# A change to a kernel

A Trainium2 kernel in raw Bass. Each change is traced through the code before it is run; then its result is given, and at the end why.

## The inputs

From the reference program:

~~~python
kernel_name = 'mk_recurrent_d1_jaxref_r4_f577cb'
_drawn_inputs = setup_inputs
def setup_inputs(seed: int=0):
    np.random.seed(seed)
    _w = jnp.asarray
    def _L0_attn_setup():
        import jax, jax.numpy as jnp
        import numpy as np
        NUM_HEADS = 16
        key = jax.random.key(seed)
        ks = jax.random.split(key, 5)
        B, S, H = (2, 512, 256)
        scale = 0.02
        return {'x': jax.random.normal(ks[0], (B, S, H), dtype=jnp.float32), 'w_qkv': jax.random.normal(ks[1], (H, 3 * H), dtype=jnp.float32) * scale, 'b_qkv': jax.random.normal(ks[2], (3 * H,), dtype=jnp.float32) * scale, 'w_out': jax.random.normal(ks[3], (H, H), dtype=jnp.float32) * scale, 'b_out': jax.random.normal(ks[4], (H,), dtype=jnp.float32) * scale}
    _L0_attn_in = _L0_attn_setup()
    def _L0_ffn_setup():
        import jax, jax.numpy as jnp
        import numpy as np
        import math
        D_IN = 256
        FEATURES = (1024, 1024, 256)
        BATCH, SEQ = (8, 512)
        def _conn_dense(kernel_bool, x):
            w = jnp.where(kernel_bool, jnp.float32(1.0), jnp.float32(-1.0))
            return x @ w
        key = jax.random.key(seed)
        kx, kk0, kk1, kk2 = jax.random.split(key, 4)
        x = jax.random.normal(kx, (BATCH, SEQ, D_IN), dtype=jnp.float32)
        k0 = jax.random.randint(kk0, (2 * D_IN, FEATURES[0]), 0, 2).astype(jnp.bool_)
        k1 = jax.random.randint(kk1, (FEATURES[0], FEATURES[1]), 0, 2).astype(jnp.bool_)
        k2 = jax.random.randint(kk2, (FEATURES[1], FEATURES[2]), 0, 2).astype(jnp.bool_)
        s0 = jnp.asarray(1.0 / math.sqrt(2 * D_IN), dtype=jnp.float32)
        s1 = jnp.asarray(1.0 / math.sqrt(FEATURES[0]), dtype=jnp.float32)
        s2 = jnp.asarray(1.0 / math.sqrt(FEATURES[1]), dtype=jnp.float32)
        return {'x': x, 'k0': k0, 'k1': k1, 'k2': k2, 's0': s0, 's1': s1, 's2': s2}
    _L0_ffn_in = _L0_ffn_setup()
    _d = {'L0_attn_x': _L0_attn_in['x'], 'L0_attn_w_qkv': _L0_attn_in['w_qkv'], 'L0_attn_b_qkv': _L0_attn_in['b_qkv'], 'L0_attn_w_out': _L0_attn_in['w_out'], 'L0_attn_b_out': _L0_attn_in['b_out'], 'L0_ffn_k0': _L0_ffn_in['k0'], 'L0_ffn_k1': _L0_ffn_in['k1'], 'L0_ffn_k2': _L0_ffn_in['k2'], 'L0_ffn_s0': _L0_ffn_in['s0'], 'L0_ffn_s1': _L0_ffn_in['s1'], 'L0_ffn_s2': _L0_ffn_in['s2']}
    _x0 = _d['L0_attn_x']
    _d['L0_attn_x'] = jax.random.normal(jax.random.fold_in(jax.random.key(seed), 1), (4, 2048, 256), dtype=_x0.dtype)
    del _x0
    return _d
def setup_inputs(seed=0):
    import zlib
    import numpy as np
    out = dict(_drawn_inputs(seed))
    spreads = {}
    factors = {'L0_attn_w_qkv': 6.412,
     'L0_attn_b_qkv': 6.394,
     'L0_attn_w_out': 4.859,
     'L0_attn_b_out': 5.461}
    for name, (base, spread) in spreads.items():
        noise = np.random.default_rng([zlib.crc32(name.encode()), seed]).standard_normal(out[name].shape)
        drawn = base * np.exp(spread * noise) if base else spread * noise
        out[name] = jnp.asarray(drawn.astype(out[name].dtype))
    for name, factor in factors.items():
        out[name] = (out[name] * factor).astype(out[name].dtype)
    return out
~~~

## The kernel

This version passes the check below. Parts that the changes do not touch are left out, as marked.

~~~python
from contextlib import ExitStack
import numpy as np
import concourse.bass as bass
from concourse import mybir
F32 = mybir.dt.float32
F32R = mybir.dt.float32r
U8 = mybir.dt.uint8
ALU = mybir.AluOpType
ACT = mybir.ActivationFunctionType
AX_X = mybir.AxisListType.X
P = 128
B, S, H = 4, 2048, 256
HEADS, HD = 16, 16
EPS = 1e-5
F0 = 1024
CHUNK = 512
TT = CHUNK // P
NCHUNK = B * S // CHUNK
CPB = S // CHUNK
KH = H // P
KF = F0 // P
GH = 4
NG = HEADS // GH
GROUPS = B * NG
GW = GH * HD
VW = 32
DMA = 16
HI, LO = 0, 1
SPLIT = 2
Q_PARTS = (HI, HI, LO)
K_PARTS = (HI, LO, HI)
PARTS = len(Q_PARTS)
DEPTH = HD * PARTS
DEPTH_MAX = DEPTH + SPLIT
HALF = P // 2
HALVES = 2
PAIRS = GH // HALVES
PIECE = 256
PIECES = B * S // PIECE
PPC = CHUNK // PIECE
# ... lines 41 to 46 stand in the diff
    def __init__(self, nc):
        self.qk = nc.dram_tensor("qk_parts", [2, B, CPB, H, SPLIT, CHUNK], F32, kind="Internal").ap()
        self.v = nc.dram_tensor("v_plain", [NCHUNK, P, TT, H], F32, kind="Internal").ap()
        self.xT = nc.dram_tensor("xn_T", [NCHUNK, P, KH, CHUNK], F32, kind="Internal").ap()
        self.gate = nc.dram_tensor("gate", [NCHUNK, P, TT, H], F32, kind="Internal").ap()
        self.oT = nc.dram_tensor("heads_T", [NCHUNK, H, CHUNK], F32, kind="Internal").ap()
        self.sums = nc.dram_tensor("sums", [NCHUNK, HEADS, CHUNK], F32, kind="Internal").ap()
        self.inv = nc.dram_tensor("inv_sums", [NCHUNK, HEADS, CHUNK], F32, kind="Internal").ap()
class Kept:
    def __init__(self, nc, ctx):
        def sb(name, shape, dt=F32):
            return ctx.enter_context(nc.sbuf_tensor("k_" + name, shape, dt))
        self.identity = sb("identity", [P, P])
        self.mask = sb("mask", [P, CHUNK])
        self.w0 = sb("w0", [P, KH, F0], F32R)
        self.w1 = sb("w1", [P, KF, F0], F32R)
        self.w2 = sb("w2", [P, KF, H], F32R)
        self.sign = sb("sign", [P, 2])
# ... lines 65 to 72 stand in the diff
            return ctx.enter_context(nc.sbuf_tensor("a_" + name, shape, dt))
        def pb(name, shape):
            return ctx.enter_context(nc.psum_tensor("a_" + name, shape, F32))
        def sem(name):
            return ctx.enter_context(nc.semaphore("a_" + name))
# ... lines 78 to 83 left out
        negative = sb("negative", [P, 2])
# ... lines 85 to 91 stand in the diff
        var = sb("var", [P, TT])
        std = sb("std", [P, TT])
        inv = sb("inv", [P, TT])
        newton = sb("newton", [P, TT])
        rstd = sb("rstd", [P, TT])
        xT = [sb(f"xT{n}", [P, KH, CHUNK]) for n in range(2)]
        xT_hi = [sb(f"xT_hi{n}", [P, KH, CHUNK], F32R) for n in range(2)]
        xT_lo = [sb(f"xT_lo{n}", [P, KH, CHUNK], F32R) for n in range(2)]
        qk_parts = [sb(f"qk_parts{n}", [P, 2 * KH, SPLIT, CHUNK], F32R) for n in range(2)]
        v_out = [sb(f"v_out{n}", [P, TT, H]) for n in range(2)]
        qk_ps = pb("qk_ps", [P, 2 * KH, CHUNK])
        v_ps = pb("v_ps", [P, VU, 2, H])
        turned = pb("turned", [P, KH, CHUNK])
        consts = sem("consts")
        scales_loaded, biases_loaded = sem("scales_loaded"), sem("biases_loaded")
        wqkv_loaded = sem("wqkv_loaded")
# ... lines 108 to 114 stand in the diff
        waited = sem("waited")
        ln_stat, ln_aggr, ln_step = sem("ln_stat"), sem("ln_aggr"), sem("ln_step")
        var_ready, std_ready = sem("var_ready"), sem("std_ready")
# ... lines 118 to 124 stand in the diff
        qk_stored = [sem(f"qk_stored{n}") for n in range(2)]
        v_stored = [sem(f"v_stored{n}") for n in range(2)]
        xT_stored = [sem(f"xT_stored{n}") for n in range(2)]
# ... lines 128 to 143 stand in the diff
            load_x(1, 1)
            sp.dma_start(k0s[:], k0.rearrange("(a k p) f -> p (a k) f", a=2, p=P)
                         .rearrange("p (a k) f -> p a k f", a=2)).then_inc(k0_loaded, DMA)
# ... lines 147 to 155 stand in the diff
            def chunk(i, half, par, left):
                b, c = i // CPB, i % CPB
# ... lines 158 to 175 stand in the diff
                sp.wait_ge(xT_stored[par], (NCHUNK // 2 + 1) * DMA)
        @block.gpsimd
        def _(pool):
            pool.memset(kept.identity[:], 0.0).then_inc(consts, 1)
# ... lines 180 to 205 stand in the diff
            pool.wait_ge(blank, K_SLOTS + CPB + 1)
            pool.memset(kept.vst[:, :, :, :, HD:HD + 1], 1.0).then_inc(blank, 1)
            pool.affine_select(out=kept.mask[:, 0:P], in_=kept.mask[:, 0:P], pattern=[[1, P]], compare_op=ALU.is_ge,
                               fill=-3.0e38, base=0, channel_multiplier=-1).then_inc(blank, 1)
        @block.tensor
# ... lines 211 to 216 stand in the diff
                                          kept.identity[:])
                    mm.then_inc(turned_ready, 1)
            products = [(k, w, part) for k in range(KH)
                        for w, part in ((wqkv_hi, xT_hi), (wqkv_hi, xT_lo), (wqkv_lo, xT_hi))]
            def chunk(i, half, par, left):
                pe.wait_ge(xT_low, (i + 1) * KH)
                for m in range(2 * KH):
                    pe.wait_ge(qk_low, i * 2 * KH + m + 1)
                    for n, (k, w, part) in enumerate(products):
                        mm = pe.matmul(qk_ps[:, m], w[:, k, m * P:(m + 1) * P], part[par][:, k, :],
                                       start=(n == 0), stop=(n == len(products) - 1))
                    mm.then_inc(qk_ready, 1)
                if left:
                    turn(i + 1, 1 - par)
                for u in range(VU):
                    pe.wait_ge(v_done, i * VU + u + 1)
                    for t in range(2):
                        at = (2 * u + t) * P
                        for n, (k, w, part) in enumerate(products):
                            mm = pe.matmul(v_ps[:, u, t], part[par][:, k, at:at + P], w[:, k, 2 * H:3 * H],
                                           start=(n == 0), stop=(n == len(products) - 1))
                    mm.then_inc(v_ready, 1)
# ... lines 239 to 245 stand in the diff
            act.dma_start(scales[:, 1:2], s1.partition_broadcast(P)).then_inc(scales_loaded, DMA)
            act.dma_start(scales[:, 2:3], s2.partition_broadcast(P)).then_inc(scales_loaded, DMA)
            with nc.allow_non_contiguous_dma(reason="one bias per partition"):
                act.dma_start(bqk[:], b_qkv[0:2 * H].rearrange("(k p) -> p k", p=P)).then_inc(biases_loaded, DMA)
            for par in range(2):
                act.sem_inc(qk_stored[par], QK_STORES * DMA)
                act.sem_inc(v_stored[par], DMA)
                act.sem_inc(xT_stored[par], DMA)
# ... lines 254 to 265 stand in the diff
                    act.wait_ge(qk_ready, i * 2 * KH + m + 1)
                    act.activation(qk_parts[par][:, m, HI, :], qk_ps[:, m], ACT.Identity,
                                   bias=bqk[:, m:m + 1]).then_inc(qk_high, 1)
# ... lines 269 to 287 stand in the diff
            def statistics(j, half, par, tokens):
                if tokens[0] == 0:
                    dve.wait_ge(x_loaded[par], (half + 1) * DMA)
# ... lines 291 to 321 left out
            def chunk(i, half, par, left):
                def low(m):
                    dve.wait_ge(qk_high, i * 2 * KH + m + 1)
                    dve.scalar_tensor_tensor(qk_parts[par][:, m, LO, :], qk_ps[:, m], bqk[:, m:m + 1],
                                             qk_parts[par][:, m, HI, :].bitcast(F32), ALU.add, ALU.subtract
                                             ).then_inc(qk_low, 1)
                ahead = left > 1
                low(0)
                if ahead:
                    statistics(i + 2, half + 1, par, (0, 1))
                low(1)
                if ahead:
                    statistics(i + 2, half + 1, par, (2, 3))
                low(2)
                if ahead:
                    variance(i + 2)
                low(3)
                if ahead:
                    deviation(i + 2)
                if left:
# ... lines 342 to 347 stand in the diff
                if j == 1:
                    split_x(0, 0)
# ... lines 350 to 363 left out
            dve.tensor_tensor(kept.gate_scale[:, 2:3], kept.gate_scale[:, 0:1], kept.gate_scale[:, 1:2],
                              ALU.mult).then_inc(signs, 1)
            dve.wait_ge(signs, 5)
            dve.tensor_scalar(kept.gate_scale[:, 2:3], kept.gate_scale[:, 2:3], scales[:, 2:3], 4.0, ALU.mult,
# ... lines 368 to 374 stand in the diff
SIG_PARTS = 8
PV_LAG, M_LEAD = 2, 21
LEAD, CATCH_UP = 14, 40
# ... lines 378 to 391 left out
STEPS = len(main_steps())
# ... lines 393 to 399 left out
def attention_events():
    steps, units = main_steps(), max_units()
    out = []
    for n in range(GROUPS):
        base = n * STEPS
        for s, (c, kb, cols, start, stop) in enumerate(steps):
# ... lines 406 to 414 left out
        for u, (pair, ib, kc, k0) in enumerate(units):
# ... lines 416 to 421 left out
        for at, c, what in ((-32, 3, "load_q"), (-31, 3, "load_k"), (-26, 2, "load_q"), (-25, 2, "load_k"),
                            (-14, 1, "load_q"), (-4, 1, "load_k"), (0, 0, "load_q"), (1, 0, "load_k"),
# ... lines 424 to 429 stand in the diff
def pieces_in_order():
    per = PPC * CPB
    last = [PPC * c + k for c in reversed(range(NCHUNK - CPB, NCHUNK)) for k in range(PPC)]
    return list(range(PIECES - per)) + last
def network_events():
# ... lines 435 to 437 left out
    for k in range(PIECES):
        if k == 0:
            spans += [("L0", 0, q, 0, 8) for q in range(USES)]
        spans += [("L1", k, q, lo, hi) for q in range(USES) for lo, hi in ((0, 11), (11, 22), (22, 32))]
# ... lines 442 to 448 stand in the diff
        t, place = places[at * len(places) // len(spans)]
# ... lines 450 to 454 left out
        if end:
            use += 1
            if kind == "L2":
                for part in range(SIG_PARTS):
                    out.append((t + 2 + part // 2, 0.3 + 2 * (part % 2), "recip", k, part))
                out.append((t + 2 + SIG_PARTS // 2, 0.6, "gate", k))
            else:
# ... lines 462 to 488 stand in the diff
    return [(what, *args) for _, _, what, *args in sorted(events, key=lambda e: e[:2])]
def banks_of(order):
    out = {}
    last = {}
    free = {"exp": list(S_POOL), "ring": list(D_POOL), "f": list(F_POOL)}
# ... lines 494 to 500 stand in the diff
            bank = free[kind].pop(0)
# ... lines 502 to 506 left out
def attend_and_combine(nc, x, b_qkv, w_out, b_out, out, scratch, kept):
# ... lines 508 to 513 left out
    banks = banks_of(order)
# ... lines 515 to 517 left out
    NROWS = HALVES * PAIRS * TT
    with ExitStack() as ctx:
        def sb(name, shape, dt=F32):
            return ctx.enter_context(nc.sbuf_tensor("b_" + name, shape, dt))
        def pb(name, shape):
# ... lines 523 to 537 stand in the diff
        u0_hi = sb("u0_hi", [P, KF, PIECE], F32R)
        u0_lo = sb("u0_lo", [P, KF, PIECE], F32R)
# ... lines 540 to 544 left out
        wo = sb("wo", [P, KH, H])
        bo = sb("bo", [P, H])
        bv = sb("bv", [P, KH])
        gate = sb("gate", [P, TT, H])
        xs = sb("xs", [P, TT, H])
        heads_T = sb("heads_T", [P, KH, CHUNK])
# ... lines 551 to 562 stand in the diff
        exp_done = sem("exp_done")
        masked = sem("masked")
        pv_done = sem("pv_done")
        out_done = sem("out_done")
        ring_ready, ring_read = sem("ring_ready"), sem("ring_read")
        neg_done = sem("neg_done")
        max_high = sem("max_high")
        max_rows = sem("max_rows")
# ... lines 571 to 584 stand in the diff
        sig_added, sig_done = sem("sig_added"), sem("sig_done")
        gate_done, gate_stored = sem("gate_done"), sem("gate_stored")
        block = ctx.enter_context(nc.Block())
        x_t, out_t = (a.rearrange("b s h -> (b s) h") for a in (x, out))
        def chunk_of(c):
            return CPB - 1 - c
        def f_bank(use):
            return ps[:, banks["F", use][0]].rearrange("p (t n) -> p t n", t=FPU)
        @block.sync
# ... lines 594 to 621 stand in the diff
                        sp.wait_ge(v_placed, (g - 1) * CPB + chunk_of(c) + 1)
                    b, gg = g // NG, g % NG
# ... lines 624 to 635 left out
                elif what == "M":
                    uses += HALVES
                elif what == "fold_bias":
# ... lines 639 to 644 stand in the diff
                        row = gg * GW + h * HD
                        sp.dma_start(scratch.oT[b * CPB + c, row:row + HD, :], sums_T[h * VW:h * VW + HD, :]
                                     ).then_inc(o_stored[c], DMA)
                    sp.dma_start(scratch.sums[b * CPB + c, gg * GH:(gg + 1) * GH, :], sums_T[HD::VW, :]
                                 ).then_inc(o_stored[c], DMA)
                elif what == "fetch":
                    e, i = arg
                    if e > 0:
                        sp.wait_ge(y_stored, e * DMA)
                    sp.wait_ge(gate_stored, (max(pieces.index(PPC * i + k) for k in range(PPC)) + 1) * DMA)
                    sp.dma_start(gate[:], scratch.gate[i]).then_inc(fetched, DMA)
# ... lines 656 to 682 stand in the diff
                    k, = arg
# ... lines 684 to 694 left out
                elif what == "load_bias":
                    sp.dma_start(wo[:], w_out.rearrange("(k p) f -> p k f", p=P)).then_inc(weights, DMA)
                    sp.dma_start(bo[:], b_out.partition_broadcast(P)).then_inc(weights, DMA)
# ... lines 698 to 707 stand in the diff
                if what == "mask":
# ... lines 709 to 752 left out
                elif what == "bias":
# ... lines 754 to 757 left out
                    pool.tensor_tensor(gated_bias[:, rows], gate[:, rows], bo[:].unsqueeze(1).to_broadcast([P, FPU, H]),
                                       ALU.mult).then_inc(gated, 1)
                    pool.wait_ge(gated, 2 * e + half + 1)
# ... lines 761 to 772 stand in the diff
                    pe.wait_ge(exp_done, count)
                elif reader == "ring":
                    pe.wait_ge(ring_read, count)
                elif reader == "f":
                    pe.wait_ge(f_read, count)
                return ps[:, bank]
            for place, (what, *arg) in enumerate(order):
# ... lines 780 to 790 left out
                elif what == "M":
# ... lines 792 to 798 left out
                    for j in range(HALVES):
                        rows = slice(j * HALF, j * HALF + DEPTH)
                        pe.matmul(outs[j], qst[rows, c, pair, i * P:(i + 1) * P],
                                  kst[rows, k_slot(kc, g % 2), pair, k1:CHUNK], start=True, stop=True
                                  ).then_inc(ring_ready, 1)
# ... lines 804 to 809 stand in the diff
                    g, s = arg
                    c, kb, cols, start, stop = steps[s]
# ... lines 812 to 853 left out
                elif what == "project":
                    e, i, half = arg
                    dst = claimed((place, 0)).rearrange("p (t h) -> p t h", h=H)
                    pe.wait_ge(scaled, KH * (e + 1))
# ... lines 858 to 866 stand in the diff
                if what == "S":
                    g, s, pair = arg
# ... lines 869 to 902 left out
        def _(dve):
# ... lines 904 to 910 left out
            for place, (what, *arg) in enumerate(order):
# ... lines 912 to 944 left out
                elif what == "fold_bias":
                    dve.wait_ge(weights, 3 * DMA)
                    dve.tensor_tensor(bo[:], filled((place, 0))[:, 0:H], bo[:], ALU.add).then_inc(ring_read, 1)
                    dve.wait_ge(ring_read, uses)
# ... lines 949 to 964 stand in the diff
        kept = Kept(nc, ctx)
# ... lines 966 to 986 left out
~~~

## The check

Each version is built for the chip and then run in the instruction-level simulator with its race detector on. The run must end, and the outputs must be finite and agree with the reference within bounds. A version can fail by a data race, a semaphore race, a deadlock, NaN or inf, wrong values, a read of memory that it has not written, or a refusal by the build. The simulator fills memory that was never written with NaN and refuses most reads of bytes that still belong to an earlier tile.

## Change 1, to the kernel above

~~~diff
--- before.py
+++ after.py
@@ -41,6 +41,7 @@
 FPU = 2
 USES = KF // FPU
 K_SLOTS = CPB + 2
+LOADED_EARLY = (3, 2)
 def k_slot(kc, par):
     return kc if kc < 2 else 2 * kc - 2 + par
 class Scratch:
@@ -65,8 +66,22 @@
         self.gate_scale = sb("gate_scale", [P, 4])
         self.kst = sb("kst", [P, K_SLOTS, PAIRS, CHUNK], F32R)
         self.vst = sb("vst", [P, CPB, TT, GH, VW])
+        self.qst = sb("qst", [P, CPB, PAIRS, CHUNK], F32R)
+        self.xf = sb("xf", [P, KH, PIECE])
+        self.q_loaded = [ctx.enter_context(nc.semaphore(f"k_q_loaded{c}")) for c in range(CPB)]
+        self.k_loaded = [ctx.enter_context(nc.semaphore(f"k_k_loaded{c}")) for c in range(CPB)]
+        self.x_loaded = ctx.enter_context(nc.semaphore("k_x_loaded"))
+def load_parts(sp, scratch, w, dst, parts, g, c, done):
+    b, gg = g // NG, g % NG
+    for r, part in enumerate(parts):
+        src = scratch.qk[w, b, c, gg * GW:(gg + 1) * GW, part]
+        src = src.rearrange("(p j d) n -> j d p n", j=HALVES, d=HD)
+        for j in range(HALVES):
+            row = j * HALF + r * HD
+            sp.dma_start(dst[row:row + HD].bitcast(F32), src[j]).then_inc(done, DMA)
 def normalise_and_project(nc, x, w_qkv, b_qkv, k0, k1, k2, s0, s1, s2, scratch, kept):
     LN_STEPS = 3
+    FIRST_LOADS = 2
     VU = TT // 2
     with ExitStack() as ctx:
         def sb(name, shape, dt=F32):
@@ -85,7 +100,7 @@
         k0s = sb("k0s", [P, 2, KH, F0], U8)
         k1s = sb("k1s", [P, KF, F0], U8)
         k2s = sb("k2s", [P, KF, H], U8)
-        w0_parts = sb("w0_parts", [P, 2, KH, F0], F32R)
+        minus_one = sb("minus_one", [P, 1])
         xs = [sb(f"xs{n}", [P, TT, H]) for n in range(2)]
         stats = sb("stats", [P, TT, 6])
         mean_var = sb("mean_var", [P, TT, 2])
@@ -108,7 +123,7 @@
         wqkv_split = sem("wqkv_split")
         k0_loaded, k1_loaded, k2_loaded = sem("k0_loaded"), sem("k1_loaded"), sem("k2_loaded")
         signs = sem("signs")
-        w0_step = sem("w0_step")
+        w0_first = sem("w0_first")
         w_ready = sem("w_ready")
         blank = sem("blank")
         x_loaded = [sem(f"x_loaded{n}") for n in range(2)]
@@ -118,7 +133,7 @@
         rstd_ready = sem("rstd_ready")
         xn_ready = sem("xn_ready")
         turned_ready = sem("turned_ready")
-        xT_high, xT_low = sem("xT_high"), sem("xT_low")
+        xT_high, xT_low, xT_copied = sem("xT_high"), sem("xT_low"), sem("xT_copied")
         qk_ready, v_ready = sem("qk_ready"), sem("v_ready")
         qk_high, qk_low = sem("qk_high"), sem("qk_low")
         v_done = sem("v_done")
@@ -128,16 +143,13 @@
         QK_STORES = 2 * KH
         block = ctx.enter_context(nc.Block())
         x_t = x.rearrange("b s h -> (b s) h")
-        def over_chunks(engine, chunk):
-            with engine.Fori(0, NCHUNK // 2 - 2) as pair:
-                for par in range(2):
-                    chunk(2 * pair + par, pair, par, 3)
-            for i in range(NCHUNK - 4, NCHUNK):
+        def over_chunks(chunk):
+            for i in range(NCHUNK):
                 chunk(i, i // 2, i % 2, NCHUNK - 1 - i)
         @block.sync
         def _(sp):
             def load_x(j, par):
-                src = x_t[bass.ds(j * CHUNK, CHUNK), :].rearrange("(t p) h -> p t h", p=P)
+                src = x_t[j * CHUNK:(j + 1) * CHUNK, :].rearrange("(t p) h -> p t h", p=P)
                 sp.dma_start(xs[par][:], src).then_inc(x_loaded[par], DMA)
             load_x(0, 0)
             sp.dma_start(wqkv[:], w_qkv.rearrange("(k p) f -> p k f", p=P)).then_inc(wqkv_loaded, DMA)
@@ -147,9 +159,8 @@
             sp.dma_start(k1s[:], k1.rearrange("(k p) f -> p k f", p=P)).then_inc(k1_loaded, DMA)
             sp.dma_start(k2s[:], k2.rearrange("(k p) f -> p k f", p=P)).then_inc(k2_loaded, DMA)
             def store_xT(j, par):
-                sp.wait_ge(xT_high, (j + 1) * KH)
-                sp.dma_start(scratch.xT[bass.ds(j, 1)].rearrange("o p k n -> p (o k) n"),
-                             xT[par][:]).then_inc(xT_stored[par], DMA)
+                sp.wait_ge(xT_copied, (j + 1) * KH)
+                sp.dma_start(scratch.xT[j], xT[par][:]).then_inc(xT_stored[par], DMA)
             sp.wait_ge(turned_ready, KH)
             load_x(2, 0)
             store_xT(0, 0)
@@ -158,18 +169,25 @@
                 for k in range(2 * KH):
                     w, ft = k // KH, k % KH
                     sp.wait_ge(qk_low, (i + 1) * 2 * KH + k + 1)
-                    dst = scratch.qk[w, bass.ds(b, 1), bass.ds(c, 1), ft * P:(ft + 1) * P]
-                    sp.dma_start(dst.rearrange("o q p s n -> p (o q s) n"),
-                                 qk_parts[par][:, k].bitcast(F32)).then_inc(qk_stored[par], DMA)
+                    dst = scratch.qk[w, b, c, ft * P:(ft + 1) * P]
+                    sp.dma_start(dst, qk_parts[par][:, k].bitcast(F32)).then_inc(qk_stored[par], DMA)
                 if left > 2:
                     sp.wait_ge(turned_ready, (i + 2) * KH)
                     load_x(i + 3, 1 - par)
+                if left == FIRST_LOADS:
+                    sp.wait_ge(xT_stored[0], 2 * DMA)
+                    sp.dma_start(kept.xf[:], scratch.xT[0, :, :, 0:PIECE]).then_inc(kept.x_loaded, DMA)
+                    for n in range(2):
+                        sp.wait_ge(qk_stored[n], 3 * QK_STORES * DMA)
+                    sp.wait_ge(blank, K_SLOTS)
+                    for c in LOADED_EARLY:
+                        load_parts(sp, scratch, 1, kept.kst[:, k_slot(c, 0)], K_PARTS, 0, c, kept.k_loaded[c])
+                        load_parts(sp, scratch, 0, kept.qst[:, c], Q_PARTS, 0, c, kept.q_loaded[c])
+                sp.wait_ge(v_done, (i + 2) * VU)
+                sp.dma_start(scratch.v[i], v_out[par][:]).then_inc(v_stored[par], DMA)
                 if left:
                     store_xT(i + 1, 1 - par)
-                sp.wait_ge(v_done, (i + 2) * VU)
-                sp.dma_start(scratch.v[bass.ds(i, 1)].rearrange("o p t h -> p (o t) h"),
-                             v_out[par][:]).then_inc(v_stored[par], DMA)
-            over_chunks(nc.sync, chunk)
+            over_chunks(chunk)
             for par in range(2):
                 sp.wait_ge(qk_stored[par], (NCHUNK // 2 + 1) * QK_STORES * DMA)
                 sp.wait_ge(v_stored[par], (NCHUNK // 2 + 1) * DMA)
@@ -180,26 +198,10 @@
             pool.wait_ge(consts, 1)
             pool.affine_select(out=kept.identity[:], in_=kept.identity[:], pattern=[[-1, P]],
                                compare_op=ALU.not_equal, fill=1.0, base=0, channel_multiplier=1).then_inc(consts, 1)
-            pool.wait_ge(xT_low, KH)
-            pool.wait_ge(k0_loaded, DMA)
-            for k in range(KH):
-                for a in range(2):
-                    pool.tensor_scalar(w0_parts[:, a, k], k0s[:, a, k], 2.0, 0.0, ALU.mult, ALU.add).then_inc(w0_step, 1)
-            pool.wait_ge(w0_step, 2 * KH)
-            for k in range(KH):
-                for half in range(2):
-                    cols = slice(half * F0 // 2, (half + 1) * F0 // 2)
-                    pool.tensor_tensor(kept.w0[:, k, cols], w0_parts[:, 0, k, cols].bitcast(F32),
-                                       w0_parts[:, 1, k, cols].bitcast(F32), ALU.subtract).then_inc(w_ready, 1)
-            pool.wait_ge(k1_loaded, DMA)
-            for k in range(KF):
-                pool.tensor_scalar(kept.w1[:, k, :], k1s[:, k, :], 2.0, -1.0, ALU.mult, ALU.add).then_inc(w_ready, 1)
-            pool.wait_ge(k2_loaded, DMA)
-            for k in range(0, KF, 4):
-                pool.tensor_scalar(kept.w2[:, k:k + 4, :], k2s[:, k:k + 4, :], 2.0, -1.0, ALU.mult, ALU.add
-                                   ).then_inc(w_ready, 1)
+            pool.memset(minus_one[:], -1.0).then_inc(consts, 1)
             for slot in range(K_SLOTS):
                 pool.memset(kept.kst[:, slot].bitcast(F32), 1.0).then_inc(blank, 1)
+            pool.wait_ge(xT_low, KH)
             for c in range(CPB):
                 pool.memset(kept.vst[:, c], 0.0).then_inc(blank, 1)
             pool.memset(kept.mask[:], 0.0).then_inc(blank, 1)
@@ -211,6 +213,8 @@
         def _(pe):
             def turn(j, par):
                 pe.wait_ge(xn_ready, (j + 1) * TT)
+                if j > 0:
+                    pe.wait_ge(xT_copied, j * KH)
                 for ft in range(KH):
                     for t in range(TT):
                         mm = pe.transpose(turned[:, ft, t * P:(t + 1) * P], xs[par][:, t, ft * P:(ft + 1) * P],
@@ -239,7 +243,7 @@
             pe.wait_ge(consts, 2)
             turn(0, 0)
             pe.wait_ge(wqkv_split, 2)
-            over_chunks(nc.tensor, chunk)
+            over_chunks(chunk)
         @block.scalar
         def _(act):
             act.dma_start(scales[:, 0:1], s0.partition_broadcast(P)).then_inc(scales_loaded, DMA)
@@ -254,12 +258,28 @@
             def std_of(j):
                 act.wait_ge(var_ready, j + 1)
                 act.activation(std[:], var[:], ACT.Sqrt).then_inc(std_ready, 1)
-            def copy_turned(j, half, par):
+            def copy_high(j, par):
+                for ft in range(KH):
+                    act.wait_ge(turned_ready, j * KH + ft + 1)
+                    act.activation(xT_hi[par][:, ft, :], turned[:, ft, :], ACT.Copy).then_inc(xT_high, 1)
+            def copy_whole(j, half, par):
                 act.wait_ge(xT_stored[par], (half + 1) * DMA)
                 for ft in range(KH):
-                    act.wait_ge(turned_ready, j * KH + ft + 1)
-                    act.activation(xT[par][:, ft, :], turned[:, ft, :], ACT.Copy)
-                    act.activation(xT_hi[par][:, ft, :], turned[:, ft, :], ACT.Copy).then_inc(xT_high, 1)
+                    act.wait_ge(xT_low, j * KH + ft + 1)
+                    act.activation(xT[par][:, ft, :], turned[:, ft, :], ACT.Copy).then_inc(xT_copied, 1)
+            def convert(n):
+                if n < KH:
+                    act.wait_ge(k0_loaded, DMA)
+                    act.activation(kept.w0[:, n, :], k0s[:, 0, n, :], ACT.Copy, scale=2.0).then_inc(w0_first, 1)
+                elif n < KH + KF:
+                    act.wait_ge(k1_loaded, DMA)
+                    act.activation(kept.w1[:, n - KH, :], k1s[:, n - KH, :], ACT.Identity, bias=minus_one[:],
+                                   scale=2.0).then_inc(w_ready, 1)
+                elif n < KH + KF + 2:
+                    act.wait_ge(k2_loaded, DMA)
+                    four = slice((n - KH - KF) * 4, (n - KH - KF + 1) * 4)
+                    act.activation(kept.w2[:, four, :], k2s[:, four, :], ACT.Identity, bias=minus_one[:],
+                                   scale=2.0).then_inc(w_ready, 1)
             def chunk(i, half, par, left):
                 act.wait_ge(qk_stored[par], (half + 1) * QK_STORES * DMA)
                 for m in range(2 * KH):
@@ -269,19 +289,25 @@
                 if left > 1:
                     std_of(i + 2)
                 if left:
-                    copy_turned(i + 1, half + par, 1 - par)
+                    copy_high(i + 1, 1 - par)
                 act.wait_ge(v_stored[par], (half + 1) * DMA)
                 for u in range(VU):
                     act.wait_ge(v_ready, i * VU + u + 1)
                     act.activation(v_out[par][:, 2 * u:2 * u + 2, :], v_ps[:, u], ACT.Copy).then_inc(v_done, 1)
+                if left:
+                    copy_whole(i + 1, half + par, 1 - par)
+                if i > 0:
+                    convert(i - 1)
             act.sem_inc(v_done, VU)
             std_of(0)
             act.wait_ge(wqkv_loaded, DMA)
             act.activation(wqkv_hi[:], wqkv[:], ACT.Copy).then_inc(wqkv_split, 1)
-            copy_turned(0, 0, 0)
+            copy_high(0, 0)
             std_of(1)
+            copy_whole(0, 0, 0)
+            act.wait_ge(consts, 3)
             act.wait_ge(biases_loaded, DMA)
-            over_chunks(nc.scalar, chunk)
+            over_chunks(chunk)
         @block.vector
         def _(dve):
             dve.sem_inc(qk_low, 2 * KH)
@@ -342,6 +368,11 @@
                     split_x(i + 1, 1 - par)
                 if ahead:
                     scaled(i + 2, par, range(TT))
+                if KH <= i < 2 * KH:
+                    k = i - KH
+                    dve.wait_ge(w0_first, k + 1)
+                    dve.scalar_tensor_tensor(kept.w0[:, k, :], k0s[:, 1, k, :], -2.0, kept.w0[:, k, :].bitcast(F32),
+                                             ALU.mult, ALU.add).then_inc(w_ready, 1)
             for j in range(2):
                 statistics(j, 0, j, range(TT))
                 variance(j)
@@ -368,7 +399,7 @@
                               ALU.mult).then_inc(signs, 1)
             dve.wait_ge(signs, 6)
             dve.tensor_scalar(kept.gate_scale[:, 3:4], kept.gate_scale[:, 2:3], -1.0, None, ALU.mult).then_inc(signs, 1)
-            over_chunks(nc.vector, chunk)
+            over_chunks(chunk)
 KB = S // P
 P_SLOTS = 4
 U_SLOTS = 2
@@ -424,6 +455,8 @@
                             (-12, 3, "load_v"), (-8, 2, "load_v"), (-5, 1, "load_v"), (-1, 0, "load_v"),
                             (-9, 3, "place_v"), (-5, 2, "place_v"), (-1, 1, "place_v"), (3, 0, "place_v")):
             if n == 0 and what != "place_v":
+                if c in LOADED_EARLY and what != "load_v":
+                    continue
                 at = min(at, -LEAD - 1)
             out.append((base + at, 3.5, what, n, c))
     return out
@@ -442,7 +475,7 @@
         if k + 1 < PIECES:
             spans += [("L0", k + 1, q, 0, 8) for q in range(USES)]
         spans += [("L2", k, 0, lo, hi) for lo, hi in ((0, 11), (11, 22), (22, 32))]
-    out = [(-LEAD - 1, 3.6, "load_x", 0), (-LEAD - 1, 3.7, "split_x", 0)]
+    out = [(-LEAD - 1, 3.7, "split_x", 0)]
     use = split = 0
     needed = {}
     for at, (kind, k, q, lo, hi) in enumerate(spans):
@@ -462,27 +495,24 @@
                 split += 1
                 needed["L1" if kind == "L0" else "L2", k] = split
     return out
-COMBINE = (("fetch", 0), ("fetch_heads", 0), ("invert", 1), ("bias", 2), ("spread", 4), ("scale", 5),
-           ("project", 8))
-COMBINE_LATE = (("fetch", 0), ("fetch_heads", 0), ("invert", 1), ("bias", 1), ("spread", 2), ("scale", 3),
-                ("project", 5))
-COMBINE_LAST = (("fetch", -8), ("bias", -6), ("fetch_heads", 0), ("invert", 0.1), ("spread", 0.2), ("scale", 0.3),
-                ("project", 0.4))
+COMBINE = (("fetch", 0), ("fetch_heads", 0), ("bias", 2), ("invert", 3), ("spread", 5), ("scale", 6), ("project", 9))
+COMBINE_LATE = (("fetch", 0), ("fetch_heads", 0), ("bias", 1), ("invert", 2), ("spread", 3), ("scale", 4),
+                ("project", 6))
 def combine_events():
     out = []
     chunks = [(n * STEPS + 4, n - NG, COMBINE) for n in range(NG, GROUPS - 1)]
     base = (GROUPS - 1) * STEPS
-    chunks += [(base, NCHUNK - CPB - 1, COMBINE), (base + 11, NCHUNK - 1, COMBINE_LATE),
-               (base + 18, NCHUNK - 2, COMBINE_LATE), (base + 28, NCHUNK - 3, COMBINE_LATE),
-               (base + STEPS + PV_LAG + 1, NCHUNK - 4, COMBINE_LAST)]
+    chunks += [(base, NCHUNK - CPB - 1, COMBINE), (base + 12, NCHUNK - 1, COMBINE_LATE),
+               (base + 20, NCHUNK - 2, COMBINE_LATE), (base + 28, NCHUNK - 3, COMBINE_LATE),
+               (base + 35, NCHUNK - 4, COMBINE_LATE)]
     for e, (t, i, stages) in enumerate(chunks):
         for n, (what, gap) in enumerate(stages):
             if what in ("bias", "scale", "project"):
-                spread = 0.5 if stages is COMBINE_LAST and what != "bias" else 1
-                out += [(t + gap + spread * half, 1.0 + 0.001 * n, what, e, i, half) for half in range(2)]
+                out += [(t + gap + half, 1.0 + 0.001 * n, what, e, i, half) for half in range(2)]
             else:
                 out.append((t + gap, 3.7 + 0.001 * n, what, e, i))
-    return out
+    out += [(base + 34, 3.9, "last_weights"), (base + STEPS + PV_LAG, 1.0, "last_sums")]
+    return out + [(base + STEPS + PV_LAG, 2.0 + half, "last_project", half) for half in range(2)]
 def in_order():
     events = attention_events() + network_events() + combine_events()
     events += [(-LEAD - 1, 3.8, "load_bias"), (4, 1.0, "fold_bias")]
@@ -494,7 +524,8 @@
     counts = {"exp": 0, "ring": 0, "f": 0}
     for at, (what, *arg) in enumerate(order):
         kind, number = {"S": ("exp", HALVES), "M": ("ring", HALVES), "negmax": ("ring", 1), "fold_bias": ("ring", 1),
-                        "project": ("ring", 1), "F": ("f", 1)}.get(what, (None, 0))
+                        "project": ("ring", 1), "last_sums": ("ring", 1), "last_project": ("ring", 1),
+                        "F": ("f", 1)}.get(what, (None, 0))
         if what == "F" and arg[6] != 0:
             continue
         for k in range(number):
@@ -523,15 +554,13 @@
             return ctx.enter_context(nc.psum_tensor("b_" + name, shape, F32))
         def sem(name):
             return ctx.enter_context(nc.semaphore("b_" + name))
-        identity, mask, kst, vst = kept.identity, kept.mask, kept.kst, kept.vst
-        qst = sb("qst", [P, CPB, PAIRS, CHUNK], F32R)
+        identity, mask, kst, vst, qst, xf = kept.identity, kept.mask, kept.kst, kept.vst, kept.qst, kept.xf
         v_in = sb("v_in", [P, CPB, TT, GW])
         probs = sb("probs", [P, P_SLOTS, GH, CHUNK])
         part_max = [sb(f"part_max{n}", [P, NROWS, CPB]) for n in range(2)]
         neg_max = sb("neg_max", [P, P])
         max_parts = sb("max_parts", [NROWS, SPLIT, P], F32R)
         sums_T = sb("sums_T", [P, CHUNK])
-        xf = sb("xf", [P, KH, PIECE])
         x_hi = sb("x_hi", [P, KH, PIECE], F32R)
         x_lo = sb("x_lo", [P, KH, PIECE], F32R)
         u = sb("u", [P, U_SLOTS, FPU, PIECE])
@@ -551,12 +580,14 @@
         sums = sb("sums", [P, HEADS * CHUNK // P])
         inv = sb("inv", [P, KH, CHUNK])
         gated_bias = inv[:].rearrange("p k n -> p (k n)").rearrange("p (t h) -> p t h", h=H)
+        LAST_HEADS = (NG - 1) * GH
+        LAST_ROWS = LAST_HEADS * HD - P
+        sum_of, wo_last = xf[:, 0, 0:P], xf[:, 1, 0:H]
         bv_wide = heads_T[:, :, 0:P]
         ps = pb("ps", [P, len(S_POOL + D_POOL + F_POOL), CHUNK])
         pv_ps = pb("pv_ps", [P, CHUNK])
         padded = sem("padded")
-        q_loaded = [sem(f"q_loaded{c}") for c in range(CPB)]
-        k_loaded = [sem(f"k_loaded{c}") for c in range(CPB)]
+        q_loaded, k_loaded, x_loaded = kept.q_loaded, kept.k_loaded, kept.x_loaded
         v_loaded = [sem(f"v_loaded{c}") for c in range(CPB)]
         v_placed = sem("v_placed")
         s_ready = sem("s_ready")
@@ -571,14 +602,16 @@
         o_stored = [sem(f"o_stored{c}") for c in range(CPB)]
         O_STORES = GH + 1
         weights, bv_spread, bias_added = sem("weights"), sem("bv_spread"), sem("bias_added")
-        fetched, heads_fetched = sem("fetched"), sem("heads_fetched")
+        fetched, sums_fetched, heads_fetched = sem("fetched"), sem("sums_fetched"), sem("heads_fetched")
         FETCHES = 2
         gated, bias_done = sem("gated"), sem("bias_done")
         inverted, inv_stored, inv_spread = sem("inverted"), sem("inv_stored"), sem("inv_spread")
         PER = P // HD
         scaled = sem("scaled")
         y_gated, y_ready, y_stored = sem("y_gated"), sem("y_ready"), sem("y_stored")
-        x_loaded = sem("x_loaded")
+        last_blank, last_loaded = sem("last_blank"), sem("last_loaded")
+        last_summed, last_inverted, last_scaled = sem("last_summed"), sem("last_inverted"), sem("last_scaled")
+        last_projected, last_gated = sem("last_projected"), sem("last_gated")
         x_high, x_split = sem("x_high"), sem("x_split")
         f_ready, f_read = sem("f_ready"), sem("f_read")
         u_high, u_split = sem("u_high"), sem("u_split")
@@ -594,28 +627,20 @@
         def _(sp):
             def tokens(a, i):
                 return a[i * CHUNK:(i + 1) * CHUNK, :].rearrange("(t p) h -> p t h", p=P)
-            def load_parts(w, dst, parts, g, c, done):
-                b, gg = g // NG, g % NG
-                for r, part in enumerate(parts):
-                    src = scratch.qk[w, b, c, gg * GW:(gg + 1) * GW, part]
-                    src = src.rearrange("(p j d) n -> j d p n", j=HALVES, d=HD)
-                    for j in range(HALVES):
-                        row = j * HALF + r * HD
-                        sp.dma_start(dst[row:row + HD].bitcast(F32), src[j]).then_inc(done, DMA)
             uses = 0
             for what, *arg in order:
                 if what == "load_q":
                     g, c = arg
                     if g > 0:
                         sp.wait_ge(s_ready, (g - 1) * SCORES + (last_step[c] + 1) * GH)
-                    load_parts(0, qst[:, c], Q_PARTS, g, c, q_loaded[c])
+                    load_parts(sp, scratch, 0, qst[:, c], Q_PARTS, g, c, q_loaded[c])
                 elif what == "load_k":
                     g, c = arg
                     if c >= 2 and g > 1:
                         sp.wait_ge(s_ready, (g - 2) * SCORES + (last_key[c] + 1) * GH)
                     elif c < 2 and g > 0:
                         sp.wait_ge(s_ready, (g - 1) * SCORES + (last_key[c] + 1) * GH)
-                    load_parts(1, kst[:, k_slot(c, g % 2)], K_PARTS, g, c, k_loaded[c])
+                    load_parts(sp, scratch, 1, kst[:, k_slot(c, g % 2)], K_PARTS, g, c, k_loaded[c])
                 elif what == "load_v":
                     g, c = arg
                     if g > 0:
@@ -639,6 +664,8 @@
                     uses += 1
                 elif what == "keep":
                     g, c = arg
+                    if (g, c) == (GROUPS - 1, 0):
+                        continue
                     b, gg = g // NG, g % NG
                     sp.wait_ge(out_done, g * CPB + chunk_of(c) + 1)
                     for h in range(GH):
@@ -656,27 +683,48 @@
                     sp.dma_start(xs[:], tokens(x_t, i)).then_inc(fetched, DMA)
                 elif what == "fetch_heads":
                     e, i = arg
-                    sp.wait_ge(o_stored[i % CPB], (i // CPB + 1) * NG * O_STORES * DMA)
-                    sp.dma_start(sums[:], scratch.sums[i].rearrange("h (j n) -> (h j) n", j=P // HEADS)
-                                 ).then_inc(heads_fetched, DMA)
-                    sp.dma_start(heads_T[:], scratch.oT[i].rearrange("(k p) n -> p k n", p=P)
-                                 ).then_inc(heads_fetched, DMA)
+                    if e < NCHUNK - 1:
+                        sp.wait_ge(o_stored[i % CPB], (i // CPB + 1) * NG * O_STORES * DMA)
+                        sp.dma_start(sums[:], scratch.sums[i].rearrange("h (j n) -> (h j) n", j=P // HEADS)
+                                     ).then_inc(sums_fetched, DMA)
+                        sp.dma_start(heads_T[:], scratch.oT[i].rearrange("(k p) n -> p k n", p=P)
+                                     ).then_inc(heads_fetched, DMA)
+                    else:
+                        sp.wait_ge(o_stored[i % CPB], (GROUPS - 1) * O_STORES * DMA)
+                        sp.dma_start(sums[0:LAST_HEADS * P // HEADS],
+                                     scratch.sums[i, 0:LAST_HEADS].rearrange("h (j n) -> (h j) n", j=P // HEADS)
+                                     ).then_inc(sums_fetched, DMA)
+                        sp.dma_start(heads_T[:, 0, :], scratch.oT[i, 0:P]).then_inc(heads_fetched, DMA)
+                        sp.dma_start(heads_T[0:LAST_ROWS, 1, :], scratch.oT[i, P:P + LAST_ROWS]).then_inc(heads_fetched, DMA)
                 elif what == "invert":
                     e, i = arg
+                    n = HEADS if e < NCHUNK - 1 else LAST_HEADS
                     sp.wait_ge(inverted, e + 1)
-                    sp.dma_start(scratch.inv[i].rearrange("h (j n) -> (h j) n", j=P // HEADS), sums[:]
-                                 ).then_inc(inv_stored, DMA)
+                    sp.dma_start(scratch.inv[i, 0:n].rearrange("h (j n) -> (h j) n", j=P // HEADS),
+                                 sums[0:n * P // HEADS]).then_inc(inv_stored, DMA)
                 elif what == "spread":
                     e, i = arg
                     sp.wait_ge(inv_stored, (e + 1) * DMA)
                     sp.wait_ge(bias_done, 2 * (e + 1))
                     src = scratch.inv[i].rearrange("(k h) n -> h k n", k=KH)
                     for h in range(PER):
-                        sp.dma_start(inv[h * HD:(h + 1) * HD], src[h].partition_broadcast(HD)).then_inc(inv_spread, DMA)
+                        n = KH if e < NCHUNK - 1 or PER + h < LAST_HEADS else 1
+                        sp.dma_start(inv[h * HD:(h + 1) * HD, 0:n], src[h, 0:n].partition_broadcast(HD)
+                                     ).then_inc(inv_spread, DMA)
+                elif what == "last_weights":
+                    sp.wait_ge(last_blank, 2)
+                    for h in range(GH):
+                        row = (LAST_HEADS + h) * HD
+                        sp.dma_start(wo_last[h * VW:h * VW + HD], w_out[row:row + HD, :]).then_inc(last_loaded, DMA)
+                elif what == "last_project":
+                    half, = arg
+                    rows = slice(half * FPU, (half + 1) * FPU)
+                    sp.wait_ge(y_ready, 2 * NCHUNK + half + 1)
+                    sp.dma_start(tokens(out_t, NCHUNK - CPB)[:, rows], xs[:, rows]).then_inc(y_stored, DMA)
                 elif what == "project":
                     e, i, half = arg
                     uses += 1
-                    if half == 1:
+                    if half == 1 and e < NCHUNK - 1:
                         sp.wait_ge(y_ready, 2 * (e + 1))
                         sp.dma_start(tokens(out_t, i), xs[:]).then_inc(y_stored, DMA)
                 elif what == "load_x":
@@ -698,10 +746,10 @@
                     with nc.allow_non_contiguous_dma(reason="one bias per partition"):
                         sp.dma_start(bv[:], b_qkv[2 * H:3 * H].rearrange("(k p) -> p k", p=P)).then_inc(weights, DMA)
             for c in range(CPB):
-                sp.wait_ge(o_stored[c], GROUPS * O_STORES * DMA)
+                sp.wait_ge(o_stored[c], (GROUPS - (c == 0)) * O_STORES * DMA)
             sp.wait_ge(gate_stored, PIECES * DMA)
             sp.wait_ge(inv_stored, NCHUNK * DMA)
-            sp.wait_ge(y_stored, NCHUNK * DMA)
+            sp.wait_ge(y_stored, (NCHUNK + 1) * DMA)
         @block.gpsimd
         def _(pool):
             for what, *arg in order:
@@ -761,12 +809,18 @@
                     pool.tensor_tensor(xs[:, rows], xs[:, rows], gated_bias[:, rows], ALU.add).then_inc(bias_done, 1)
                 elif what == "scale":
                     e, i, k = arg
-                    pool.wait_ge(heads_fetched, (e + 1) * FETCHES * DMA)
+                    n = P if e < NCHUNK - 1 or k == 0 else LAST_ROWS
+                    pool.wait_ge(heads_fetched, (e + 1 + (e == NCHUNK - 1)) * DMA)
                     pool.wait_ge(inv_spread, (e + 1) * PER * DMA)
-                    pool.tensor_tensor(heads_T[:, k, :], heads_T[:, k, :], inv[:, k, :], ALU.mult).then_inc(scaled, 1)
+                    pool.tensor_tensor(heads_T[0:n, k, :], heads_T[0:n, k, :], inv[0:n, k, :], ALU.mult).then_inc(scaled, 1)
+                elif what == "last_weights":
+                    pool.memset(xf[:], 0.0).then_inc(last_blank, 1)
+                    pool.wait_ge(last_blank, 1)
+                    at = sum_of.rearrange("p (h w) -> p h w", w=VW)
+                    pool.affine_select(out=at, in_=at, pattern=[[-VW, GH], [0, VW]], compare_op=ALU.not_equal, fill=1.0,
+                                       base=-HD, channel_multiplier=1).then_inc(last_blank, 1)
         @block.tensor
         def _(pe):
-            pe.wait_ge(padded, 1)
             def claimed(use):
                 bank, reader, count = banks[use]
                 if reader == "exp":
@@ -804,6 +858,7 @@
                 elif what == "negmax":
                     g, c = arg
                     dst = claimed((place, 0))
+                    pe.wait_ge(padded, 1)
                     pe.wait_ge(neg_done, g * CPB + chunk_of(c) + 1)
                     pe.transpose(dst[:, 0:P], neg_max[:], identity[:]).then_inc(ring_ready, 1)
                 elif what == "PV":
@@ -858,9 +913,26 @@
                     for t in range(FPU):
                         at = (half * FPU + t) * P
                         for k in range(KH):
-                            mm = pe.matmul(dst[:, t], heads_T[:, k, at:at + P], wo[:, k, :],
+                            n = P if e < NCHUNK - 1 or k == 0 else LAST_ROWS
+                            mm = pe.matmul(dst[:, t], heads_T[0:n, k, at:at + P], wo[0:n, k, :],
                                            start=(k == 0), stop=(k == KH - 1))
                     mm.then_inc(ring_ready, 1)
+                elif what == "last_sums":
+                    dst = claimed((place, 0))
+                    pe.wait_ge(out_done, GROUPS * CPB)
+                    pe.wait_ge(last_blank, 2)
+                    for half in range(2):
+                        cols = slice(half * PIECE, (half + 1) * PIECE)
+                        pe.matmul(dst[:, cols], sum_of, sums_T[:, cols], start=True, stop=True).then_inc(last_summed, 1)
+                elif what == "last_project":
+                    half, = arg
+                    dst = claimed((place, 0)).rearrange("p (t h) -> p t h", h=H)
+                    pe.wait_ge(last_scaled, half + 1)
+                    pe.wait_ge(last_loaded, GH * DMA)
+                    for t in range(FPU):
+                        at = (half * FPU + t) * P
+                        mm = pe.matmul(dst[:, t], sums_T[:, at:at + P], wo_last, start=True, stop=True)
+                    mm.then_inc(last_projected, 1)
         @block.scalar
         def _(act):
             for place, (what, *arg) in enumerate(order):
@@ -949,16 +1021,36 @@
                     dve.sem_inc(bias_added, 1)
                 elif what == "invert":
                     e, i = arg
-                    dve.wait_ge(heads_fetched, (e + 1) * FETCHES * DMA)
-                    dve.reciprocal(sums[:], sums[:]).then_inc(inverted, 1)
+                    rows = slice(0, P if e < NCHUNK - 1 else LAST_HEADS * P // HEADS)
+                    dve.wait_ge(sums_fetched, (e + 1) * DMA)
+                    dve.reciprocal(sums[rows], sums[rows]).then_inc(inverted, 1)
                 elif what == "project":
                     e, i, half = arg
                     rows = slice(half * FPU, (half + 1) * FPU)
                     src = filled((place, 0)).rearrange("p (t h) -> p t h", h=H)
                     dve.wait_ge(bias_done, 2 * (e + 1))
-                    dve.tensor_tensor(gate[:, rows], src, gate[:, rows], ALU.mult).then_inc(ring_read, 1)
+                    dve.wait_ge(scaled, KH * (e + 1))
+                    dve.tensor_tensor(gated_bias[:, rows], src, gate[:, rows], ALU.mult).then_inc(ring_read, 1)
                     dve.wait_ge(ring_read, uses)
-                    dve.tensor_tensor(xs[:, rows], xs[:, rows], gate[:, rows], ALU.add).then_inc(y_ready, 1)
+                    dve.tensor_tensor(xs[:, rows], xs[:, rows], gated_bias[:, rows], ALU.add).then_inc(y_ready, 1)
+                elif what == "last_sums":
+                    src = ps[:, banks[place, 0][0]]
+                    for half in range(2):
+                        cols = slice(half * PIECE, (half + 1) * PIECE)
+                        dve.wait_ge(last_summed, 2)
+                        dve.reciprocal(heads_T[:, 0, cols], src[:, cols]).then_inc(last_inverted, 1)
+                        dve.wait_ge(last_inverted, half + 1)
+                        dve.tensor_tensor(sums_T[:, cols], sums_T[:, cols], heads_T[:, 0, cols], ALU.mult
+                                          ).then_inc(last_scaled, 1)
+                elif what == "last_project":
+                    half, = arg
+                    rows = slice(half * FPU, (half + 1) * FPU)
+                    src = ps[:, banks[place, 0][0]].rearrange("p (t h) -> p t h", h=H)
+                    dve.wait_ge(last_projected, half + 1)
+                    dve.tensor_tensor(gated_bias[:, rows], src, gate[:, rows], ALU.mult).then_inc(last_gated, 1)
+                    dve.wait_ge(last_gated, half + 1)
+                    dve.wait_ge(y_ready, 2 * NCHUNK)
+                    dve.tensor_tensor(xs[:, rows], xs[:, rows], gated_bias[:, rows], ALU.add).then_inc(y_ready, 1)
 def build(nc, a, out):
     scratch = Scratch(nc)
     with ExitStack() as ctx:
~~~

### Trace

1. Hunks in order.
 - `LOADED_EARLY`. `qst`, `xf` and the semaphores `q_loaded`, `k_loaded`, `x_loaded` move into `Kept`. `load_parts` becomes global.
 - Phase a: `w0_parts` goes, and `minus_one`, `w0_first`, `xT_copied` arrive. Loops are unrolled. SP gains early loads and stores v before xT.
 - Pool loses the weight conversions. ACT gains `copy_high`, `copy_whole`, `convert`. DVE finishes `w0`.
 - Phase b: events for the early loads go. `COMBINE` tables and times change, with new events `last_weights`, `last_sums`, `last_project`. `banks_of` counts two of them as ring uses.
 - SP: fetches are split, the last keep is skipped, and the last chunk takes 12 heads from DRAM and 4 from `sums_T`. Pool, PE and DVE get the matching branches. `padded` moves to `negmax`. Project writes `gated_bias`.

2. Space in phase a. Kept: 0.5+2+8+32+8+24+8 = 82.5 KiB, plus `qst` 16 KiB and `xf` 2 KiB. Phase a: if the unprinted lines hold `wqkv` and its two parts, 18 KiB, with k0s/k1s/k2s 14, xs 8, xT and parts 24, `qk_parts` 32, `v_out` 8, which makes 104. In bytes: 102912 + 106496 = 209408, plus a few hundred, against about 208 KiB = 212992. It fits on the printed figures; phase b only moves buffers.

3. Turned PSUM. PE `turn(j)` waits `xT_copied >= j*KH`. ACT's `copy_whole` waits `xT_low >= j*KH+ft+1`, so ACT reads a bank after DVE has finished with it. For j=1 PE needs 2, given by `copy_whole(0,0,0)` ahead of the chunks. For j=15, `copy_whole(14)` runs at the end of ACT chunk 13. No cycle shows: `copy_whole(i+1)` needs DVE's split in chunk i, and the store two chunks back.

4. SP order. At chunk i, v waits `(i+2)*VU` before `store_xT(i+1)`. ACT produces those v increments before `copy_whole(i+1)`, so nothing circular. `load_x(i+3)` is issued before either. Closed.

5. Early loads at i=13. `xT_stored[0] >= 32` means the initial 16 plus store 0; store 2 cannot begin until `copy_whole(2,1,0)` sees 32. `qk_stored[n] >= 3*QK_STORES*DMA` covers the initial amount and chunks 0,2 or 1,3; chunk 4 or 5 starts only after the same value. `blank >= 6` covers all `kst` memsets. Slots are 4 and 2. Closed.

6. Weights. ACT writes 2a, then DVE adds -2b, equal to (2a-1)-(2b-1). `convert(0)` runs in ACT chunk 1 and DVE waits `w0_first >= 1` in chunk 2. `n` reaches 11 at i=12, so all 12 conversions run. `minus_one` is covered by `consts >= 3`.

7. Last chunk's partial heads. `LAST_HEADS`=12, `LAST_ROWS`=64. Spread gives n=2 for h<4 and n=1 otherwise, which fills `inv[0:64,1]` and `inv[:,0]`. `heads_fetched` for e=15 is 15+2 = 17 DMAs, as waited. `o_stored[0]` wants 15 groups, all kept. `y_stored` ends at 15+2 = 17 = NCHUNK+1. The affine value `p - 32h - 16` puts the ones at the sum rows. Arithmetic closes.

8. `gated_bias` aliases `inv`. DVE project writes it after `scaled >= KH*(e+1)`, so Pool has read `inv`. The next bias follows `fetched`, itself behind `y_stored`. Closed.

9. `xf` is cleared in `last_weights` with no printed wait on the last `split_x`. Which earlier Pool wait covers piece 31 is in lines left out; not decided.

10. Place of the last events. The combine with e=15 starts at base+35 with `COMBINE_LATE`, project gap 6, so project half 0 has key (base+41, 1.006) and half 1 has (base+42, 1.006). `last_sums` has key (base+STEPS+PV_LAG, 1.0). Causal steps of 128 keys by 512 queries are 4+8+12+16 = 40, though `main_steps` itself is not printed; `PV_LAG` is 2, giving (base+42, 1.0). The sort uses `e[:2]`, so the order is project 0, `last_sums`, project 1, `last_project` 0 and 1.

11. Does that order hurt? `heads_T` is scratch in `last_sums`: `dve.reciprocal(heads_T[:, 0, cols], src[:, cols])`. Its wait is `last_summed >= 2`, incremented by the two PE matmuls of `last_sums`. PE then issues project half 1, which reads `heads_T[0:n, k, at:at + P]` with k=0 and `at` = 256 and 384. DVE writes columns 0:256, then 256:512.

12. Is there an ordering line? PE project 1 waits its bank claim and `scaled >= 32`, both about earlier work, never `last_inverted`. DVE's `last_sums` precedes its own project 1 wait and has nothing about project 1's matmuls. `out_done` is waited by PE before the sums. So the read and the write of `heads_T[:,0,256:512]` are unordered. If DVE wins, reciprocals enter the product; if PE wins, the numbers survive, but the race detector still sees the pair. Only STEPS above 40 would put project 1 first.

13. Ring counts. `banks_of` counts `last_sums` as a ring use, yet DVE increments `last_inverted`, not `ring_read`. Say project 0 is use N+1; `last_sums` is N+2, project 1 is N+3, but real reads end at N+2. With two ring banks, `last_project` 1 would claim project 1's bank and wait for N+3 for ever. With three banks it claims `last_sums`'s bank, needs N+2, and proceeds. Pool sizes and the rest of `banks_of` are left out, so this is only possible, and it would be met after the pair of step 12.

14. Weighing. Phase a closes. The strongest fault is `heads_T` overwritten by DVE in `last_sums` beside PE's project half 1, resting on 40 steps. The ring count is a second, later risk, leading to a hang. The forecast is a data race on `heads_T`.

Verdict before the run: it fails with a data race (chance of passing: 27 in 100).

### Result

The version failed with a data race.

~~~text
RaceCondition: Single-core race (core 0)
WRITE(b_heads_T) without proper synchronization with prior op READ(b_heads_T) which is PE instruction #14913, but this WRITE is only synchronized with PE instructions through #14912.
Prior Instruction I-29214 :  PE Matmult wait:S[b_scaled]>=32 out=[dt.float32@b_ps_set+2560:[[3584, 128], [1, 256]]] in=[dt.float32@b_wo_set:[[512, 128], [1, 256]], dt.float32@b_heads_T_set+256:[[1024, 128], [1, 128]]] start_tensor_calc=True stop_tensor_calc=False tile_size=(128, 128) tile_position=(0, 0) 
Current Instruction I-42156 : DVE Reciprocal wait:S[b_last_summed]>=2 out=[dt.float32@b_heads_T_set+256:[[1024, 128], [1, 256]]] in=[dt.float32@b_ps_set+2304:[[3584, 128], [1, 256]]]  update:S[b_last_inverted]++1
~~~

## Trying a fix

Steps 11 and 12 found this fault: DVE `Reciprocal` of `last_sums` half 1 writes `b_heads_T` at +256, PE #14913 is project half 1 reading it, and only #14912 is covered by `last_summed` >= 2. A repair must issue project half 1 before `last_sums`; step 13's missing `ring_read` increment is mended too.

~~~diff
--- before.py
+++ after.py
@@ -512,5 +512,5 @@
             else:
                 out.append((t + gap, 3.7 + 0.001 * n, what, e, i))
-    out += [(base + 34, 3.9, "last_weights"), (base + STEPS + PV_LAG, 1.0, "last_sums")]
+    out += [(base + 34, 3.9, "last_weights"), (base + STEPS + PV_LAG, 1.5, "last_sums")]
     return out + [(base + STEPS + PV_LAG, 2.0 + half, "last_project", half) for half in range(2)]
 def in_order():
@@ -1043,4 +1043,5 @@
                         dve.tensor_tensor(sums_T[:, cols], sums_T[:, cols], heads_T[:, 0, cols], ALU.mult
                                           ).then_inc(last_scaled, 1)
+                    dve.sem_inc(ring_read, 1)
                 elif what == "last_project":
                     half, = arg
~~~

Key 1.5 sorts `last_sums` after project half 1 at 1.006, so `last_summed` follows every PE read of `heads_T`. The added increment comes after the wait for both reciprocals and supplies the use that `banks_of` counts; no later `filled` call depends on the old count. With two ring banks `last_project` 1 needs it. The never executed tail, with `gated_bias` reused on DVE, and the left-out bank lines remain the risk. A pass is likely. Chance of passing: 83 in 100.

The patched version passed the check.

The run confirms that the pair on `heads_T` is ordered and the tail ends with right values; the patched version was not run on a chip. It cures the fault and gives up only issuing `last_sums` ahead of project half 1. The try said that a repair must issue project half 1 before `last_sums`; that is one repair, not the only one, since a scratch buffer other than `heads_T` would also take the write away from that read. The added `ring_read` increment rests on guesses at the left-out bank lines and `filled`, and no run tested it alone. The order still hangs on event times.

## Why change 1 failed

A wait covers PE work only up to the instruction that incremented; the message shows it, since the wait on `last_summed` covers #14912 and not #14913. The Trainium skill's TensorE page adds that matmuls complete in program order. Before the change, in the printed code only the next chunk's fetch and scaling rewrote `heads_T` after a projection, and SP's wait on `y_stored` kept them behind it.

A chip is exposed too: the engines are independent and no semaphore holds the overwrite back. Which engine would win there was not run.

The trace in hindsight. The forecast was right. Steps 10 to 12 decided it, and they hold. Step 10 guessed 40 steps because `main_steps` is left out; the reported instruction order bears it out. Step 2 assumed unprinted buffers, and step 8 leaned on the unprinted waits of the bias branch.

Step 13's ring count was only a possible hang. The patched version adds one `ring_read` increment for `last_sums` and ran to the end, which does not show whether the version without it would hang. Step 9's clear of `xf` stands unchanged in the patched version and drew no report.

To carry over. When a change reuses a live buffer as scratch and places events by numeric times, compute the sort keys around the new event. Then check, for every other engine that still reads the old contents, that the writer waits on an increment from the last such read or from work ordered after it. If the keys put a read after the increment that is waited on, move the event, add a wait that covers the read, or use other scratch.
